# A change to a kernel

A Trainium2 kernel in raw Bass. Each change is traced through the code before it is run; then its result is given, and at the end why.

## The inputs

From the reference program:

~~~python
kernel_name = 'mk_xattn_ffn_d1_seqx_r4_08d96b'
~~~

The reference program's inputs, by name, type and shape:

~~~text
x: float32 [16, 256, 256]
ctx_1024: float32 [16, 256, 256]
L0_xattn_w_q: float32 [256, 256]
L0_xattn_w_k: float32 [256, 256]
L0_xattn_w_v: float32 [256, 256]
L0_xattn_w_o: float32 [256, 256]
L0_ffn_q_node_w: float32 [15, 256]
L0_ffn_q_node_b: float32 [15]
L0_ffn_q_w1: float32 [16, 256, 64]
L0_ffn_q_b1: float32 [16, 64]
L0_ffn_q_w2: float32 [16, 64, 256]
L0_ffn_q_b2: float32 [16, 256]
L0_ffn_k_node_w: float32 [15, 256]
L0_ffn_k_node_b: float32 [15]
L0_ffn_k_w1: float32 [16, 256, 64]
L0_ffn_k_b1: float32 [16, 64]
L0_ffn_k_w2: float32 [16, 64, 256]
L0_ffn_k_b2: float32 [16, 256]
L0_ffn_v_node_w: float32 [15, 256]
L0_ffn_v_node_b: float32 [15]
L0_ffn_v_w1: float32 [16, 256, 64]
L0_ffn_v_b1: float32 [16, 64]
L0_ffn_v_w2: float32 [16, 64, 256]
L0_ffn_v_b2: float32 [16, 256]
~~~

## The kernel

This version passes the check below. Parts that the changes do not touch are left out, as marked.

~~~python
from contextlib import ExitStack
import concourse.bass as bass
import numpy as np
from concourse import mybir
FP, BF, FR, I32 = mybir.dt.float32, mybir.dt.bfloat16, mybir.dt.float32r, mybir.dt.int32
ALU, ACT, AX = mybir.AluOpType, mybir.ActivationFunctionType, mybir.AxisListType
P = 128
NB, S, D = 16, 256, 256
T = S // P
C = D // P
NH = 16
DK = D // NH
# ... lines 13 to 16 left out
TREES, LEAVES, NODES, HID = 3, 16, 15, 64
TL = TREES * LEAVES
RUN = P
NTOK = NB * S
BLOCKS = (NTOK - LEAVES) // RUN + LEAVES
BLOCKS += -BLOCKS % 8
ROWS = BLOCKS * RUN
EPS = 1e-5
NEG = -3.0e38
SC = DK ** -0.5
SC2 = D ** -0.5
# ... lines 28 to 33 stand in the diff
W2, B1 = C * HID, C * HID + D
WROW = B1 + 1
HORDER = [8 * c + 2 * g + par for c in range(C) for par in range(HQ) for g in range(4)]
def build(nc, x, ctxT, wqT, wkT, wvT, woT, nodeT, nodeb, leafw1, leafw2, out):
    ctx = ExitStack()
    scope = ExitStack()
    with ctx:
        def sb(name, shape, dt=FP, at=ctx):
            return at.enter_context(nc.sbuf_tensor(name, shape, dt))
        def sem(name):
            return ctx.enter_context(nc.semaphore(name))
        def sems(name, n=2):
            return [sem(f"{name}{i}") for i in range(n)]
        xs_dram = [nc.dram_tensor(f"xs_dram{t}", [ROWS, D], FP, kind="Internal").ap() for t in range(TREES)]
        parts_dram = [nc.dram_tensor(f"parts_dram{i}", [2, C, 2, P, S], FP, kind="Internal").ap() for i in range(2)]
        ys_dram = [nc.dram_tensor(f"ys_dram{t}", [ROWS, D], FP, kind="Internal").ap() for t in range(TREES)]
        x1_dram = nc.dram_tensor("x1_dram", [NTOK, D], FP, kind="Internal").ap()
        ident = sb("ident", [P, P])
        identb = sb("identb", [P, P], BF)
# ... lines 53 to 66 stand in the diff
        def at(name, shape, dt=FP):
            return sb(name, shape, dt, scope)
# ... lines 69 to 75 stand in the diff
        xn = [at(f"xn{i}", [P, T, D]) for i in range(2)]
        xnT = at("xnT", [P, C * S])
        q_hi, q_lo, k_hi, k_lo = ([at(f"{n}{i}", [P, C, S], FR) for i in range(2)]
# ... lines 79 to 81 left out
        vp = [at(f"vp{i}", [P, T, NH, 32]) for i in range(2)]
        pt = at("pt", [P, NH, 384])
        mneg = [at(f"mneg{i}", [P, T, NH]) for i in range(2)]
        m_hi, m_lo = at("m_hi", [NH, S], FR), at("m_lo", [NH, S], FR)
        nd = [at(f"nd{i}", [P, C * S]) for i in range(HQ)]
        rden = [at(f"rden{i}", [P, T * C * 4]) for i in range(HQ)]
# ... lines 88 to 94 stand in the diff
        ve1, ve2, rs1, rs2 = (at(n, [P, T]) for n in ("ve1", "ve2", "rs1", "rs2"))
        mhalf = at("mhalf", [P, T])
        sc = at("sc", [P, T, TREES * NODES])
# ... lines 98 to 124 stand in the diff
        prT = [sb(f"prT{i}", [P, T, S]) for i in range(2)]
        m2, mb2, sum2, rsum2 = ([sb(f"{n}{i}", [P, T]) for i in range(2)]
                                for n in ("m2", "mb2", "sum2", "rsum2"))
        x1r = [sb(f"x1r{i}", [P, T, D]) for i in range(U)]
        res = [sb(f"res{i}", [P, T, D]) for i in range(U)]
# ... lines 130 to 152 stand in the diff
        q_in, k_in = sem("q_in"), sem("k_in")
        qk_in, v_in = sems("qk_in", U), sems("v_in", U)
        (idx_cp, tq_ps, qT_sb, tk_ps, kT_sb, s2_ps, m2_sb, mb2_sb, e2_sb, rs2_sb, pT_ps, pT_sb, o_ps,
         res_sb) = (sem(n) for n in ("idx_cp tq_ps qT_sb tk_ps kT_sb s2_ps m2_sb mb2_sb e2_sb rs2_sb "
                                     "pT_ps pT_sb o_ps res_sb").split())
        x1r_in, r_out = sems("x1r_in", U), sems("r_out", U)
        def ge(eng, semaphore, value):
            if not isinstance(value, int) or value > 0:
# ... lines 161 to 182 stand in the diff
        def _(sp):
            def load_x(b, s):
                ge(sp, xn_done, T * (b - 1))
                sp.dma_start(xt[s][:], x[bass.ds(b * S, S), :].rearrange("(t p) d -> p t d", p=P)).then_inc(x_in[s], 16)
            def load_c(b, s):
                ge(sp, v_ps, b - 1)
                sp.dma_start(ct[s][:], ctxT[bass.ds(b * D, D), :].rearrange("(c p) k -> p c k", p=P)).then_inc(c_in[s], 16)
# ... lines 190 to 192 left out
            def unload(b, n, s, m):
# ... lines 194 to 199 left out
                for r, part in enumerate((hi, lo)):
                    sp.dma_start(parts_dram[s][m, :, r].rearrange("c p k -> p c k"), part[s][:].bitcast(FP)).then_inc(unloaded[s], 16)
            def stack(b, s, r, ms=(0, 1)):
# ... lines 203 to 206 left out
                    return parts_dram[s][m, c, r0:r1].rearrange("r (d h e) k -> (r d) h e k", h=4, e=HQ)[:, :, par, :]
                for m, full, at_row, src in ((0, q4, 0, rows(0, 0, 2)), (0, q4, 2, rows(0, 1, 2)), (0, q4, 3, rows(0, 0, 1)),
                                             (1, k4, 0, rows(1, 0, 2)), (1, k4, 2, rows(1, 0, 2))):
# ... lines 210 to 216 stand in the diff
                    stack(b + 1, 1 - u, 2)
                if has(b, 1):
# ... lines 219 to 229 stand in the diff
                    ge(sp, x1_sb, b - 1)
                    sp.dma_start(x1_dram[bass.ds((b - 2) * S, S), :].rearrange("(t p) d -> p t d", p=P),
                                 x1[u][:]).then_inc(x1_out[u], 16)
                if has(b, 2):
                    sp.wait_ge(unloaded[u], 64 * (n + 1) + 32)
                    unload(b + 2, n + 1, u, 1)
                    stack(b + 2, u, 0, ms=(0,))
                    sp.wait_ge(unloaded[u], 64 * (n + 2))
                    stack(b + 2, u, 0, ms=(1,))
                if has(b, 3) and not early:
                    load_c(b + 3, 1 - u)
                if has(b, 2):
                    stack(b + 2, u, 1)
# ... lines 243 to 259 stand in the diff
                g = i * UP + w
                ge(sp, xbT_ps, g + 1 - UP)
                sp.dma_start(xb[w][:], pair_rows(xs_dram[tree], g - tree * PAIRB)).then_inc(xb_in[w], 16)
            def store_pair(tree, i, w):
                g = i * UP + w
                sp.wait_ge(y_sb, g + 1)
# ... lines 266 to 280 stand in the diff
                return ap[bass.ds(b * S, S), :].rearrange("(t p) d -> p t d", p=P)
            def load_qk(i, u):
# ... lines 283 to 285 left out
                for dst, src in ((qr, q_all), (kr, k_all)):
                    sp.dma_start(dst[u][:].rearrange("p t d -> p (t d)"),
                                 src[:, bass.ds(b, 1), :].rearrange("p o n -> p (o n)")).then_inc(qk_in[u], 16)
# ... lines 289 to 306 left out
                    load_x1r(i, u)
            for u in range(U):
# ... lines 309 to 315 stand in the diff
            def project(ps, w, actT):
# ... lines 317 to 321 left out
            def scores(b, n, u, j):
# ... lines 323 to 329 left out
                for e in range(2):
                    last = mm(S_BANKS[:, e, P:S + P], identb[:], mask2[:], start=False, stop=True)
                last.then_inc(s_ps, 1)
# ... lines 333 to 339 stand in the diff
                    t, ps, q, k = 2 * p + e, ST_BANKS[:, e, :], q4[u], k4[u]
                    mm(ps[:, 0:S], k[0:KM, t, 0:P], q[0:KM, t, :], start=True, stop=True)
                    last = mm(ps[:, S:S + P], k[0:KM, t, P:S], q[0:KM, t, P:S], start=True, stop=True)
# ... lines 343 to 365 left out
            def step(b, n, u):
                for j in range(PAIRS):
# ... lines 368 to 390 left out
                    if j == 2 and has(b, -3):
# ... lines 392 to 398 left out
                        mm(G6[:, 256:256 + TL], onesb[:], o[:, TL:2 * TL], start=False, stop=True
                           ).then_inc(rank_ps, 1)
                    if j == 3 and has(b, 2):
# ... lines 402 to 404 left out
                        project(G7, wk, lambda c: ct[u][:, c, :]).then_inc(k_ps, 1)
                    if j == 3 and has(b, -1):
# ... lines 407 to 419 stand in the diff
                        pe.wait_ge(kh_sb, upto(b, 2))
                        pe.wait_ge(kl_sb, upto(b, 2))
# ... lines 422 to 452 left out
                    if j == 7 and has(b, 3):
# ... lines 454 to 457 left out
                        for t in range(T):
                            for c in range(C):
                                last = nc.tensor.transpose(G6[:, c * S + t * P:c * S + t * P + P],
                                                           xn[1 - u][:, t, c * P:c * P + P], ident[:])
# ... lines 462 to 468 stand in the diff
                pe.wait_ge(xb_in[u], 16 * (i + 1))
# ... lines 470 to 564 left out
        def _(act):
# ... lines 566 to 575 left out
            def step(b, n, u):
                for j in range(PAIRS):
                    if j == 0 and has(b, 2):
                        act.wait_ge(xnT_ps, b + 3)
                        ge(act, q_ps, b + 2)
                        nc.scalar.copy(xnT[:], G6[:]).then_inc(xnT_sb, 1)
                    if j == 2 and has(b, 2):
                        act.wait_ge(q_ps, b + 3)
                        ge(act, unloaded[u], 64 * (n + 1))
                        nc.scalar.copy(q_hi[u][:].rearrange("p c k -> p (c k)"), G7[:]).then_inc(qh_sb, 1)
                    if j == 3 and has(b, -1):
                        weighed(b, 0)
                    if j == 7 and has(b, -1):
                        act.wait_ge(aT_ps, b)
                        ge(act, wo_ps, b - 1)
                        nc.scalar.copy(aT[:], W_BANKS[1][:]).then_inc(aT_sb, 1)
# ... lines 592 to 601 stand in the diff
                        act.wait_ge(xn2T_ps, b - 1)
                        ge(act, node_ps, b - 2)
                        nc.scalar.copy(xn2T[:], G6[:]).then_inc(xn2T_sb, 1)
                    if j == 6 and has(b, 1):
                        act.wait_ge(v_ps, b + 2)
                        ge(act, pv_ps, 4 * b)
                        nc.scalar.copy(vp[1 - u][:].rearrange("p t h c -> p (t h) c")[:, :, 0:DK],
                                       G7[:].rearrange("p (m c) -> p m c", c=DK)).then_inc(v_sb, 1)
                    if j >= LAG and has(b, 0):
                        exps(b, j - LAG)
                    if j < LAG and has(b, -1):
                        exps(b - 1, j + PAIRS - LAG)
                    if j == 1 and has(b, 0):
                        act.wait_ge(mh_sb, b + 1)
                        act.wait_ge(ml_sb, b + 1)
                        ge(act, st_ps, PAIRS * (b - 1))
                        act.dma_start(q4[u][KS:KS + 1, :, :].bitcast(FP), m_hi[:].bitcast(FP)).then_inc(m_row, 16)
                        act.dma_start(q4[u][KS + 1:KS + 2, :, :].bitcast(FP), m_lo[:].bitcast(FP)).then_inc(m_row, 16)
            for dst, src in ((wq, wqT), (wk, wkT), (wv, wvT), (wo, woT)):
                act.dma_start(dst[:], src.rearrange("(c p) n -> p c n", p=P)).then_inc(weights, 16)
# ... lines 622 to 628 stand in the diff
                act.wait_ge(xbT_ps, g + 1)
                ge(act, h_ps, g - 1)
                nc.scalar.copy(xbT[u % 2][:].rearrange("p c e k -> p (c e k)"), banks[u % 2][:]).then_inc(xbT_sb, 1)
# ... lines 632 to 684 left out
        def _(v):
# ... lines 686 to 731 left out
            def step(b, n, u):
                for j in range(PAIRS):
# ... lines 734 to 739 left out
                    if has(b, 1):
# ... lines 741 to 743 left out
                        for t, cols in ((1, slice(0, S)), (0, slice(S, S + P))):
                            last = nc.vector.tensor_reduce(mneg[1 - u][:, t, 2 * j:2 * j + 2], S_BANKS[:, :, cols],
                                                           axis=AX.X, op=ALU.max, negate=True)
# ... lines 747 to 749 left out
                    if j == 0 and has(b, 0):
                        v.wait_ge(mT_ps, b + 1)
                        ge(v, m_row, 32 * b)
                        nc.vector.tensor_copy(m_hi[:], G6[0:NH, 0:S]).then_inc(mh_sb, 1)
                        v.wait_ge(mh_sb, b + 1)
                        nc.vector.tensor_tensor(m_lo[:], G6[0:NH, 0:S], m_hi[:].bitcast(FP), ALU.subtract).then_inc(ml_sb, 1)
                    if j == 2 and has(b, 2):
                        low_part(b, u, q_hi, q_lo, qh_sb, ql_sb)
# ... lines 758 to 769 stand in the diff
                        low_part(b, u, k_hi, k_lo, kh_sb, kl_sb)
                    if j == 4 and has(b, -1):
# ... lines 772 to 778 stand in the diff
                nc.vector.tensor_tensor(sc[:], G6[:, 0:128].rearrange("p (t m) -> p t m", t=T)[:, :, 0:TREES * NODES],
                                        ndb[:], ALU.add).then_inc(sc_sb, 1)
                v.wait_ge(sc_sb, b - 1)
                scr = sc[:].rearrange("p t (r m) -> p (t r) m", m=NODES)
                nc.vector.tensor_scalar(g2[:, :, :, 1], scr, 0.0, None, ALU.is_ge).then_inc(g_step, 1)
                nc.vector.tensor_scalar(g2[:, :, :, 0], scr, 0.0, None, ALU.is_lt).then_inc(g_step, 1)
                v.wait_ge(g_step, 2 * (b - 1))
                R = T * TREES
                src = g2[:, :, 0, :]
                for lvl, (dst, done) in enumerate(((l2[:], lvl2), (l3[:], lvl3),
# ... lines 789 to 857 stand in the diff
            v.wait_ge(hT_pad, 4)
            for u in range(2):
# ... lines 860 to 881 stand in the diff
                ge(v, s2_ps, b - 1)
# ... lines 883 to 921 left out
            finals(NB // U - 1, False)
# ... lines 923 to 933 stand in the diff
            pool.affine_select(out=m2v, in_=m2v, compare_op=ALU.is_ge, fill=NEG, base=0,
# ... lines 935 to 943 stand in the diff
                apart(gp)
                pool.tensor_scalar(ve[:], mv[:, :, 1], EPS, None, ALU.add).then_inc(var_sem, 1)
                gp.wait_ge(var_sem, b + 1)
                pool.tensor_tensor(rs[:], ve[:], mhalf[:], ALU.pow).then_inc(rstd_sem, 1)
            def select(b, p):
                gp.wait_ge(exp_sb, PAIRS * b + p + 1)
                apart(gp)
                for cols in (slice(0, P), slice(S, S + P)):
                    dg = pt[:, 2 * p:2 * p + 2, cols]
# ... lines 953 to 960 stand in the diff
                        rsqrt(b + 3, aggr1, mv1, ve1, var1, rs1, rstd1, (xn_done, T * (b + 3)))
                    if j >= LAG and has(b, 0):
# ... lines 963 to 992 stand in the diff
                    gp.indirect_dma_start(rows_all[:, t // T, (t % T) * D:(t % T) * D + D], None, ys_dram[tree],
                                          bass.IndirectOffsetOnAxis(ap=place[:, m:m + 1], axis=0)).then_inc(done, 16)
            for s in range(UP):
                gp.wait_ge(y_out[s], 16 * TREES * PAIRB // UP)
            def gather(i, u):
# ... lines 998 to 1000 left out
                pool.tensor_copy(pidx[u][:], place[:, bass.ds(b * T * TREES, T * TREES)]).then_inc(idx_cp, 1)
# ... lines 1002 to 1013 left out
def kernel(**a):
# ... lines 1015 to 1019 left out
    leafw1 = f["w1"].reshape(TREES, LEAVES, C, P, HID).transpose(0, 3, 1, 2, 4).reshape(TREES, P, LEAVES, C * HID)
    leafw2 = np.zeros((TREES, HID + 1, LEAVES, D + 1), np.float32)
# ... lines 1022 to 1042 left out
~~~

## The check

Each version is built for the chip and then run in the instruction-level simulator with its race detector on. The run must end, and the outputs must be finite and agree with the reference within bounds. A version can fail by a data race, a semaphore race, a deadlock, NaN or inf, wrong values, a read of memory that it has not written, or a refusal by the build. The simulator fills memory that was never written with NaN and refuses most reads of bytes that still belong to an earlier tile.

## Change 1, to the kernel above

~~~diff
--- before.py
+++ after.py
@@ -28,6 +28,9 @@
 PAIRS = NH // 2
 STACKS = 5
 LAG = 3
+RING = 3
+NAL = 22
+PIECES = 4
 U = 4
 UP = 4
 PAIRB = BLOCKS // 2
@@ -53,14 +56,23 @@
         mask2 = sb("mask2", [P, 2 * P], BF)
         trib = sb("trib", [P, P], BF)
         onesb = sb("onesb", [P, P], BF)
-        xn2 = sb("xn2", [P, NB, T * D])
-        onehot = sb("onehot", [P, NB, T * TL], BF)
-        rank = sb("rank", [P, NB, T * TREES])
-        count = sb("count", [P, TL])
-        PAD = LEAVES // 2
-        run = [sb(f"run{i}", [P, TREES, PAD + LEAVES]) for i in range(5)]
-        count_i = [sb(f"count_i{i}", [P, TREES, LEAVES], I32) for i in range(3)]
+        xn2s = [sb(f"xn2s{i}", [P, T, D]) for i in range(RING)]
+        wl0 = sb("wl0", [P, LEAVES, WROW])
         place = sb("place", [P, NB * T * TREES], I32)
+        cnt = [sb(f"cnt{i}", [P, TL]) for i in range(2)]
+        cnt_i = sb("cnt_i", [P, TL], I32)
+        pages = [sb(f"pages{i}", [P, TL], I32) for i in range(2)]
+        ends = [sb(f"ends{i}", [P, TL]) for i in range(2)]
+        shift = [sb(f"shift{i}", [P, TL]) for i in range(2)]
+        smask, lidx, npg, npsum, first, moved, delta, dstep, inside0, inside1, owner, owned = (
+            sb(n, [P, TL]) for n in ("smask", "lidx", "npg", "npsum", "first", "moved", "delta", "dstep",
+                                     "inside0", "inside1", "owner", "owned"))
+        pgno_i, lidx_i = sb("pgno_i", [P, 1], I32), sb("lidx_i", [P, TL], I32)
+        pgno = sb("pgno", [P, 1])
+        rk, over, jump, base, row, own = (sb(n, [P, T, TL]) for n in ("rk", "over", "jump", "base", "row", "own"))
+        placef = sb("placef", [P, T * TREES])
+        leafcol = sb("leafcol", [P, TREES])
+        leafdiag = sb("leafdiag", [P, TREES, BLOCKS], BF)
         blockleaf = sb("blockleaf", [P, TREES * BLOCKS], I32)
         pairs = [ctx.enter_context(nc.psum_tensor(f"banks{i}", [P, 2, 512], FP)) for i in range(4)]
         banks = [pairs[i // 2][:, i % 2, :] for i in range(8)]
@@ -69,7 +81,6 @@
         wq, wk, wv, wo = (at(n, [P, C, D]) for n in ("wq", "wk", "wv", "wo"))
         ndT = at("ndT", [P, C, TREES * NODES])
         ndb = at("ndb", [P, T, TREES * NODES])
-        zero = at("zero", [P, D])
         xt = [at(f"xt{i}", [P, T, D]) for i in range(2)]
         ct = [at(f"ct{i}", [P, C, S]) for i in range(2)]
         xr = [at(f"xr{i}", [P, T, D]) for i in range(2)]
@@ -88,7 +99,6 @@
         arow = at("arow", [P, T, D])
         aT = at("aT", [P, C * S])
         x1 = [at(f"x1{i}", [P, T, D]) for i in range(2)]
-        xn2s = [at(f"xn2s{i}", [P, T, D]) for i in range(2)]
         xn2T = at("xn2T", [P, C * S])
         st1, st2 = at("st1", [P, T, 6]), at("st2", [P, T, 6])
         mv1, mv2 = at("mv1", [P, T, 2]), at("mv2", [P, T, 2])
@@ -98,27 +108,17 @@
         g2 = at("g2", [P, T * TREES, NODES, 2])
         l2, l3 = at("l2", [P, T * TREES, 4]), at("l3", [P, T * TREES, 8])
         oh = [at(f"oh{i}", [P, T * TREES * LEAVES], BF) for i in range(2)]
-        rk = at("rk", [P, T, TL])
-        rp = at("rp", [P, T, TL])
         scope.close()
         wb = [sb(f"wb{i}", [P, 2, WROW]) for i in range(UP)]
         xb = [sb(f"xb{i}", [P, 2, D]) for i in range(UP)]
         xbT = [sb(f"xbT{i}", [P, C, 2, P]) for i in range(2)]
         hT = [[sb(f"hT{i}_{e}", [P, P]) for e in range(2)] for i in range(2)]
         yb = [sb(f"yb{i}", [P, 2, D]) for i in range(UP)]
-        iota_i = sb("iota_i", [P, BLOCKS], I32)
-        q_all = sb("q_all", [P, NB, T * D])
+        q_all, k_all = (sb(n, [P, NB, T * D]) for n in ("q_all", "k_all"))
         ffn = ExitStack()
-        wl = sb("wl", [P, TL, WROW], FP, ffn)
-        iota_b = sb("iota_b", [P, BLOCKS], FP, ffn)
-        offs = sb("offs", [P, TREES, LEAVES], FP, ffn)
-        tmp_p = sb("tmp_p", [P, NB * T, TL], FP, ffn)
-        placef = sb("placef", [P, NB * T, TREES], FP, ffn)
-        cmp_b = sb("cmp_b", [P, TREES, BLOCKS, LEAVES], FP, ffn)
-        leaff = sb("leaff", [P, TREES * BLOCKS], FP, ffn)
+        wl = [wl0] + [sb(f"wl{t}", [P, LEAVES, WROW], FP, ffn) for t in range(1, TREES)]
         ffn.close()
         pidx = [sb(f"pidx{i}", [P, T * TREES], I32) for i in range(U)]
-        k_all = xn2
         qr, kr, vr = ([sb(f"{n}{i}", [P, T, D]) for i in range(U)] for n in ("qr", "kr", "vr"))
         qT, kT = ([sb(f"{n}{i}", [P, C * S]) for i in range(2)] for n in ("qT", "kT"))
         pr = [sb(f"pr{i}", [P, T, S]) for i in range(2)]
@@ -130,23 +130,23 @@
         consts, weights = sem("consts"), sem("weights")
         wt_late, w_pad = sems("wt_late", TREES), sem("w_pad")
         x_in, c_in, xr_in = sems("x_in"), sems("c_in"), sems("xr_in")
-        zeroed = sem("zeroed")
         (stats1, aggr1, var1, rstd1, xn_done, xnT_ps, xnT_sb, q_ps, qh_sb, ql_sb, k_ps, kh_sb, kl_sb,
          v_ps, v_sb, s_ps, max_sb, mT_ps, mh_sb, ml_sb, st_ps, exp_sb, sel_sb, pv_ps, nd_sb, ndT_ps, rden_sb, a_sb, aT_ps, aT_sb,
-         wo_ps, x1_sb, stats2, aggr2, var2, rstd2, xn2_sb, xn2_kept, xn2T_ps, xn2T_sb, node_ps, sc_sb,
-         g_step, lvl2, lvl3, oh_sb, oh_kept, rank_ps, rk_sb, rp_sb, rank_kept, count_up) = (
+         wo_ps, x1_sb, stats2, aggr2, var2, rstd2, xn2_sb, xn2T_ps, xn2T_sb, node_ps, sc_sb,
+         g_step, lvl2, lvl3, oh_sb, rank_ps, alloc, alloc_const) = (
             sem(n) for n in
             ("stats1 aggr1 var1 rstd1 xn_done xnT_ps xnT_sb q_ps qh_sb ql_sb k_ps kh_sb kl_sb "
              "v_ps v_sb s_ps max_sb mT_ps mh_sb ml_sb st_ps exp_sb sel_sb pv_ps nd_sb ndT_ps rden_sb a_sb aT_ps aT_sb "
-             "wo_ps x1_sb stats2 aggr2 var2 rstd2 xn2_sb xn2_kept xn2T_ps xn2T_sb node_ps sc_sb "
-             "g_step lvl2 lvl3 oh_sb oh_kept rank_ps rk_sb rp_sb rank_kept count_up").split())
+             "wo_ps x1_sb stats2 aggr2 var2 rstd2 xn2_sb xn2T_ps xn2T_sb node_ps sc_sb "
+             "g_step lvl2 lvl3 oh_sb rank_ps alloc alloc_const").split())
         stacked = [sems(f"stacked_r{r}_") for r in range(4)]
         unloaded = sems("unloaded")
         passed = sem("passed")
         m_row, k_ones = sem("m_row"), sem("k_ones")
         x1_out = sems("x1_out")
-        route, iotas, placed, leaves = sem("route"), sem("iotas"), sem("placed"), sem("leaves")
-        scat = sems("scat", TREES)
+        owned_sb, leafcol_sb, leafdiag_sb, leaf_ps, leaves = (
+            sem(n) for n in "owned_sb leafcol_sb leafdiag_sb leaf_ps leaves".split())
+        scat = [sems(f"scat{t}_", RING) for t in range(TREES)]
         (xbT_ps, xbT_sb, h_ps, h_sb, y_ps, y_sb, w_cp, hT_one, hT_pad) = (
             sem(n) for n in "xbT_ps xbT_sb h_ps h_sb y_ps y_sb w_cp hT_one hT_pad".split())
         xb_in, y_out = sems("xb_in", UP), sems("y_out", UP)
@@ -161,22 +161,21 @@
                 eng.wait_ge(semaphore, value)
         def apart(eng):
             eng.sem_inc(passed)
-        def pipeline(step, eng):
-            for b in range(-3, 6):
+        def pipeline(step):
+            for b in range(-3, NB + 3):
                 step(b, b // 2, b % 2)
-            with eng.Fori(3, NB // 2 - 2) as i:
-                for u in range(2):
-                    step(i * 2 + u, i, u)
-            for b in range(NB - 4, NB + 3):
-                step(b, b // 2, b % 2)
+        def al(m, k):
+            return NAL * m + k
+        def scattered(eng, tree, m):
+            eng.wait_ge(scat[tree][m % RING], 16 * T * (m // RING + 1))
         def has(b, k):
-            return not isinstance(b, int) or 0 <= b + k < NB
+            return 0 <= b + k < NB
         def upto(b, k):
-            return min(b + k + 1, NB) if isinstance(b, int) else b + (k + 1)
+            return min(b + k + 1, NB)
         def ge_edge(eng, semaphore, b, k):
-            if isinstance(b, int):
-                ge(eng, semaphore, upto(b, k))
-        NCONST = 17
+            ge(eng, semaphore, upto(b, k))
+        NCONST = 11
+        NALC = 11
         S_BANKS, ST_BANKS, W_BANKS, G6, G7 = pairs[0], pairs[1], banks[4:6], banks[6], banks[7]
         block = ctx.enter_context(nc.Block())
         @block.sync
@@ -210,7 +209,11 @@
                     if m in ms:
                         sp.dma_start(full[s][DK * at_row:DK * at_row + src.shape[0], hs, :].bitcast(FP), src).then_inc(stacked[r][s], 16)
             def step(b, n, u):
-                early = isinstance(b, int) and b == -3
+                early = b == -3
+                if b == 0:
+                    sp.dma_start(wl0[:, :, 0:W2], leafw1[0]).then_inc(wt_late[0], 16)
+                    sp.wait_ge(w_pad, 1)
+                    sp.dma_start(wl0[0:HID + 1, :, W2:WROW], leafw2[0]).then_inc(wt_late[0], 16)
                 if has(b, 3) and not early:
                     load_x(b + 3, 1 - u)
                 if has(b, 1):
@@ -219,11 +222,6 @@
                     stack(b + 1, 1 - u, 3)
                 if has(b, 2):
                     unload(b + 2, n + 1, u, 0)
-                if has(b, 1):
-                    k = ROWS // NB
-                    for tree in range(TREES):
-                        sp.dma_start(xs_dram[tree][bass.ds((b + 1) * k, k), :].rearrange("(p r) d -> p r d", p=P),
-                                     zero[:].unsqueeze(1).to_broadcast([P, k // P, D])).then_inc(zeroed, 16)
                 if has(b, -1):
                     load_xr(b - 1, 1 - u)
                 if has(b, -2):
@@ -243,17 +241,14 @@
             load_x(0, 0)
             load_c(0, 0)
             sp.wait_ge(consts, NCONST)
-            pipeline(step, sp)
-            sp.wait_ge(count_up, NB)
-            sp.wait_ge(xn2_kept, NB)
+            pipeline(step)
             for s in range(2):
                 sp.wait_ge(x1_out[s], 16 * (NB // 2))
-            sp.wait_ge(zeroed, 16 * NB * TREES)
-            for t in range(TREES):
-                ts = slice(t * LEAVES, (t + 1) * LEAVES)
-                sp.dma_start(wl[:, ts, 0:W2], leafw1[t]).then_inc(wt_late[t], 16)
+            def load_table(t, k):
+                ls = slice(k * LEAVES // PIECES, (k + 1) * LEAVES // PIECES)
+                sp.dma_start(wl[t][:, ls, 0:W2], leafw1[t, :, ls, :]).then_inc(wt_late[t], 16)
                 sp.wait_ge(w_pad, t + 1)
-                sp.dma_start(wl[0:HID + 1, ts, W2:WROW], leafw2[t]).then_inc(wt_late[t], 16)
+                sp.dma_start(wl[t][0:HID + 1, ls, W2:WROW], leafw2[t, :, ls, :]).then_inc(wt_late[t], 16)
             def pair_rows(ap, g):
                 return ap[bass.ds(g * 2 * RUN, 2 * RUN), :].rearrange("(o p) d -> p o d", p=P)
             def load_pair(tree, i, w):
@@ -266,15 +261,16 @@
                 sp.dma_start(pair_rows(ys_dram[tree], g - tree * PAIRB), yb[w][:]).then_inc(y_out[w], 16)
             K = PAIRB // UP
             for tree in range(TREES):
-                sp.wait_ge(scat[tree], 16 * NB * T)
-                for w in range(UP):
-                    load_pair(tree, tree * K, w)
-                    if tree > 0:
-                        store_pair(tree - 1, tree * K - 1, w)
-                with sp.Fori(tree * K + 1, (tree + 1) * K) as i:
+                for m in range(NB - RING, NB):
+                    scattered(sp, tree, m)
+                for i in range(tree * K, tree * K + K):
                     for w in range(UP):
                         load_pair(tree, i, w)
-                        store_pair(tree, i - 1, w)
+                        if i > 0:
+                            store_pair((i - 1) // K, i - 1, w)
+                        if tree == 0 and i > 0 and w % 2 == 1 and (i - 1) * UP // 2 + w // 2 < 2 * PIECES:
+                            k = (i - 1) * UP // 2 + w // 2
+                            load_table(1 + k // PIECES, k % PIECES)
             for w in range(UP):
                 store_pair(TREES - 1, TREES * K - 1, w)
             def rows(ap, b):
@@ -309,7 +305,6 @@
                 store_final(NB // U - 1, u)
             for u in range(U):
                 sp.wait_ge(r_out[u], 16 * (NB // U))
-            sp.wait_ge(zeroed, 16 * NB * TREES)
         @block.tensor
         def _(pe):
             mm = nc.tensor.matmul
@@ -333,7 +328,7 @@
             def scores_T(b, u, p):
                 if p == 0:
                     pe.wait_ge(m_row, 32 * (b + 1))
-                    if isinstance(b, int) and b in (0, 1):
+                    if b in (0, 1):
                         pe.wait_ge(k_ones, b + 1)
                 ge(pe, exp_sb, PAIRS * b + p)
                 for e in range(2):
@@ -407,13 +402,13 @@
                         rows_of(b, 0)
                     if j == 4 and has(b, -2):
                         pe.wait_ge(xn2_sb, T * (b - 1))
-                        ge(pe, rk_sb, upto(b, -3))
-                        ge(pe, count_up, upto(b, -3))
+                        if has(b, -3):
+                            pe.wait_ge(alloc, al(b - 3, 3))
                         ge_edge(pe, ml_sb, b, 0)
                         for t in range(T):
                             for c in range(C):
                                 last = nc.tensor.transpose(G6[:, c * S + t * P:c * S + t * P + P],
-                                                           xn2s[u][:, t, c * P:c * P + P], ident[:])
+                                                           xn2s[(b - 2) % RING][:, t, c * P:c * P + P], ident[:])
                         last.then_inc(xn2T_ps, 1)
                     if j == 5 and has(b, 1):
                         pe.wait_ge(c_in[1 - u], 16 * (n + 1 + u))
@@ -462,7 +457,11 @@
                         last.then_inc(xnT_ps, 1)
             pe.wait_ge(consts, NCONST)
             pe.wait_ge(weights, 16 * 7)
-            pipeline(step, pe)
+            pipeline(step)
+            pe.wait_ge(leafdiag_sb, TREES)
+            pe.wait_ge(x1_sb, NB)
+            mm(G7[:, 0:TREES * BLOCKS], onesb[:], leafdiag[:].rearrange("p r b -> p (r b)"),
+               start=True, stop=True).then_inc(leaf_ps, 1)
             G = TREES * PAIRB
             def block_T(i, u):
                 g = i * UP + u
@@ -592,10 +591,6 @@
                     if j == 4 and has(b, 2):
                         act.wait_ge(k_ps, b + 3)
                         nc.scalar.copy(k_hi[u][:].rearrange("p c k -> p (c k)"), G7[:]).then_inc(kh_sb, 1)
-                    if j == 4 and has(b, -2):
-                        act.wait_ge(xn2_sb, T * (b - 1))
-                        nc.scalar.copy(xn2[:, bass.ds(b - 2, 1), :],
-                                       xn2s[u][:].rearrange("p t d -> p (t d)")).then_inc(xn2_kept, 1)
                     if j == 5 and has(b, -1):
                         weighed(b, 1)
                     if j == 5 and has(b, -2):
@@ -622,7 +617,7 @@
             act.dma_start(ndT[:], nodeT.rearrange("(c p) n -> p c n", p=P)).then_inc(weights, 16)
             for t in range(T):
                 act.dma_start(ndb[:, t, :], nodeb.to_broadcast([P, TREES * NODES])).then_inc(weights, 16)
-            pipeline(step, act)
+            pipeline(step)
             act.wait_ge(hT_one, 4)
             def copy_xT(i, u):
                 g = i * UP + u
@@ -758,12 +753,14 @@
                     if j == 2 and has(b, -2):
                         v.wait_ge(rstd2, b - 1)
                         ge(v, xn2T_ps, b - 3)
-                        ge(v, xn2_kept, b - 3)
+                        if b - 2 >= RING:
+                            for r in range(TREES):
+                                scattered(v, r, b - 2 - RING)
                         for t in range(T):
-                            nc.vector.tensor_scalar(xn2s[u][:, t, :], x1[u][:, t, :], mv2[:, t, 0:1],
+                            nc.vector.tensor_scalar(xn2s[(b - 2) % RING][:, t, :], x1[u][:, t, :], mv2[:, t, 0:1],
                                                     rs2[:, t:t + 1], ALU.subtract, ALU.mult).then_inc(xn2_sb, 1)
-                    if j == 3 and has(b, -3):
-                        ranks(b, n, u)
+                    if j >= 3 and has(b, -3):
+                        allocate(b - 3, j)
                     if j == 3 and has(b, 3):
                         norm_in(b + 3, n + 1 + u, 1 - u)
                     if j == 4 and has(b, 2):
@@ -772,7 +769,7 @@
                         divide(b, 0)
                     if j == 5 and has(b, 3):
                         norm_out(b + 3, 1 - u)
-                    if j == 5 and isinstance(b, int) and b in (-3, -2):
+                    if j == 5 and b in (-3, -2):
                         nc.vector.memset(k4[b + 3][KS:KM, :, :].bitcast(FP), 1.0).then_inc(k_ones, 1)
             def tree(b, n, u):
                 v.wait_ge(node_ps, b - 1)
@@ -789,69 +786,86 @@
                                                    (oh[u][:].rearrange("p (r l) -> p r l", l=LEAVES), oh_sb))):
                     m = 2 << lvl
                     if done is oh_sb:
-                        ge(v, oh_kept, b - 3)
                         ge(v, rank_ps, b - 3)
-                        ge(v, rp_sb, b - 3)
+                        if b >= 4:
+                            v.wait_ge(alloc, al(b - 4, 18))
                     nc.vector.tensor_tensor(dst.rearrange("p r (m e) -> p r m e", e=2),
                                             src.unsqueeze(3).to_broadcast([P, R, m, 2]),
                                             g2[:, :, m - 1:2 * m - 1, :], ALU.mult).then_inc(done, 1)
                     if done is not oh_sb:
                         v.wait_ge(done, b - 1)
                     src = dst
-            def ranks(b, n, u):
-                v.wait_ge(rank_ps, b - 2)
-                ge(v, count_up, b - 3)
-                ge(v, oh_sb, b - 2)
-                nc.vector.tensor_tensor(rk[:], G6[:, 128:256].rearrange("p (t m) -> p t m", t=T)[:, :, 0:TL],
-                                        count[:].unsqueeze(1).to_broadcast([P, T, TL]), ALU.add).then_inc(rk_sb, 1)
-                v.wait_ge(rk_sb, b - 2)
-                nc.vector.tensor_tensor(rp[:].rearrange("p t m -> p (t m)"), rk[:].rearrange("p t m -> p (t m)"),
-                                        oh[1 - u][:], ALU.mult).then_inc(rp_sb, 1)
-                nc.vector.tensor_tensor(count[:], count[:], G6[:, 256:256 + TL], ALU.add).then_inc(count_up, 1)
-                v.wait_ge(rp_sb, b - 2)
-                nc.vector.tensor_reduce(rank[:, bass.ds(b - 3, 1), :], rp[:].rearrange("p t (r l) -> p (t r) l", l=LEAVES),
-                                        axis=AX.X, op=ALU.add).then_inc(rank_kept, 1)
-                nc.vector.tensor_copy(onehot[:, bass.ds(b - 3, 1), :], oh[1 - u][:]).then_inc(oh_kept, 1)
+            def allocate(m, j):
+                s = m % 2
+                tt, ts, stt = nc.vector.tensor_tensor, nc.vector.tensor_scalar, nc.vector.scalar_tensor_tensor
+                def by_half(tile):
+                    return tile[:].unsqueeze(1).to_broadcast([P, T, TL])
+                if j == 3:
+                    if m == 0:
+                        v.wait_ge(alloc_const, NALC)
+                    v.wait_ge(rank_ps, m + 1)
+                    ge(v, alloc, al(m, 0))
+                    tt(rk[:], G6[:, 128:256].rearrange("p (t m) -> p t m", t=T)[:, :, 0:TL], by_half(cnt[s]),
+                       ALU.add).then_inc(alloc, 1)
+                    stt(cnt_i[:], G6[:, 256:256 + TL], float(RUN - 1), cnt[s][:], ALU.add, ALU.add).then_inc(alloc, 1)
+                    tt(cnt[1 - s][:], G6[:, 256:256 + TL], cnt[s][:], ALU.add).then_inc(alloc, 1)
+                if j == 4:
+                    v.wait_ge(alloc, al(m, 2))
+                    ts(pages[1 - s][:], cnt_i[:], RUN.bit_length() - 1, None, ALU.logical_shift_right).then_inc(alloc, 1)
+                    stt(over[:], rk[:], 1.0 / RUN, by_half(pages[s]), ALU.mult, ALU.is_ge).then_inc(alloc, 1)
+                    v.wait_ge(alloc, al(m, 4))
+                    tt(npg[:], pages[1 - s][:], pages[s][:], ALU.subtract).then_inc(alloc, 1)
+                    v.wait_ge(alloc, al(m, 6))
+                    nc.vector.tensor_tensor_scan(npsum[:], smask[:], npg[:], 0.0, ALU.mult, ALU.add).then_inc(alloc, 1)
+                if j == 5:
+                    v.wait_ge(alloc, al(m, 7))
+                    last = ends[s][:].rearrange("p (r l) -> p r l", l=LEAVES)[:, :, LEAVES - 1:LEAVES]
+                    tt(ends[1 - s][:].rearrange("p (r l) -> p r l", l=LEAVES), npsum[:].rearrange("p (r l) -> p r l", l=LEAVES),
+                       last.to_broadcast([P, TREES, LEAVES]), ALU.add).then_inc(alloc, 1)
+                    v.wait_ge(alloc, al(m, 8))
+                    tt(first[:], ends[1 - s][:], npg[:], ALU.subtract).then_inc(alloc, 1)
+                    v.wait_ge(alloc, al(m, 9))
+                    tt(moved[:], first[:], pages[s][:], ALU.subtract).then_inc(alloc, 1)
+                    v.wait_ge(alloc, al(m, 10))
+                    tt(delta[:], moved[:], shift[s][:], ALU.subtract).then_inc(alloc, 1)
+                if j == 6:
+                    v.wait_ge(alloc, al(m, 11))
+                    tt(jump[:], over[:], by_half(delta), ALU.mult).then_inc(alloc, 1)
+                    stt(dstep[:], npg[:], 0.0, delta[:], ALU.is_gt, ALU.mult).then_inc(alloc, 1)
+                    v.wait_ge(alloc, al(m, 12))
+                    tt(base[:], jump[:], by_half(shift[s]), ALU.add).then_inc(alloc, 1)
+                    v.wait_ge(alloc, al(m, 13))
+                    tt(shift[1 - s][:], shift[s][:], dstep[:], ALU.add).then_inc(alloc, 1)
+                    v.wait_ge(alloc, al(m, 14))
+                    stt(row[:], base[:], float(RUN), rk[:], ALU.mult, ALU.add).then_inc(alloc, 1)
+                    ts(inside0[:], first[:], pgno[:, 0:1], None, ALU.is_le).then_inc(alloc, 1)
+                    v.wait_ge(alloc, al(m, 16))
+                    tt(own[:].rearrange("p t m -> p (t m)"), row[:].rearrange("p t m -> p (t m)"), oh[s][:],
+                       ALU.mult).then_inc(alloc, 1)
+                    v.wait_ge(alloc, al(m, 17))
+                    stt(inside1[:], ends[1 - s][:], pgno[:, 0:1], inside0[:], ALU.is_gt, ALU.mult).then_inc(alloc, 1)
+                    v.wait_ge(alloc, al(m, 18))
+                    nc.vector.tensor_reduce(placef[:],
+                                            own[:].rearrange("p t (r l) -> p (t r) l", l=LEAVES),
+                                            axis=AX.X, op=ALU.add).then_inc(alloc, 1)
+                    v.wait_ge(alloc, al(m, 19))
+                    tt(owner[:], owner[:], inside1[:], ALU.add).then_inc(alloc, 1)
+                    v.wait_ge(alloc, al(m, 20))
+                    nc.vector.tensor_copy(place[:, m * T * TREES:(m + 1) * T * TREES], placef[:]).then_inc(alloc, 1)
             v.wait_ge(consts, NCONST)
             v.wait_ge(weights, 16 * 7)
-            pipeline(step, v)
-            steps = [0]
-            def done(ins):
-                steps[0] += 1
-                ins.then_inc(route, 1)
-                v.wait_ge(route, steps[0])
-            v.wait_ge(count_up, NB)
-            v.wait_ge(rank_kept, NB)
-            v.wait_ge(oh_kept, NB)
-            shift = RUN.bit_length() - 1
-            done(nc.vector.tensor_scalar(count_i[0][:].rearrange("p r l -> p (r l)"), count[:], float(RUN - 1), None, ALU.add))
-            done(nc.vector.tensor_scalar(count_i[1][:], count_i[0][:], shift, None, ALU.logical_shift_right))
-            done(nc.vector.tensor_scalar(count_i[2][:], count_i[1][:], shift, None, ALU.logical_shift_left))
-            done(nc.vector.tensor_copy(run[0][:, :, PAD:], count_i[2][:]))
-            for k in range(4):
-                w, a, o = 1 << k, run[k], run[k + 1]
-                done(nc.vector.tensor_tensor(o[:, :, PAD:], a[:, :, PAD:], a[:, :, PAD - w:PAD - w + LEAVES], ALU.add))
-            done(nc.vector.tensor_tensor(offs[:], run[4][:, :, PAD:], run[0][:, :, PAD:], ALU.subtract))
+            pipeline(step)
+            v.wait_ge(alloc, al(NB, 0))
+            nc.vector.tensor_tensor(owned[:], owner[:], lidx[:], ALU.mult).then_inc(owned_sb, 1)
+            v.wait_ge(owned_sb, 1)
+            nc.vector.tensor_reduce(leafcol[:], owned[:].rearrange("p (r l) -> p r l", l=LEAVES), axis=AX.X,
+                                    op=ALU.add).then_inc(leafcol_sb, 1)
+            v.wait_ge(leafcol_sb, 1)
             for r in range(TREES):
-                ls = slice(r * LEAVES, (r + 1) * LEAVES)
-                done(nc.vector.tensor_tensor(tmp_p[:, :, ls], onehot[:].rearrange("p b (t m) -> p (b t) m", t=T)[:, :, ls],
-                                             offs[:, r, :].unsqueeze(1).to_broadcast([P, NB * T, LEAVES]), ALU.mult))
-                done(nc.vector.tensor_reduce(placef[:, :, r], tmp_p[:, :, ls], axis=AX.X, op=ALU.add))
-                nc.vector.tensor_tensor(place[:].rearrange("p (t r) -> p t r", r=TREES)[:, :, r], placef[:, :, r],
-                                        rank[:].rearrange("p b (t r) -> p (b t) r", r=TREES)[:, :, r],
-                                        ALU.add).then_inc(placed, 1)
-            v.wait_ge(iotas, 1)
-            done(nc.vector.tensor_copy(iota_b[:], iota_i[:]))
-            for r in range(TREES):
-                last = nc.vector.tensor_tensor(cmp_b[:, r], iota_b[:].unsqueeze(2).to_broadcast([P, BLOCKS, LEAVES]),
-                                               run[4][:, r, PAD:].unsqueeze(1).to_broadcast([P, BLOCKS, LEAVES]), ALU.is_ge)
-                done(last)
-            done(nc.vector.tensor_reduce(leaff[:], cmp_b[:].rearrange("p r b l -> p (r b) l"), axis=AX.X, op=ALU.add))
-            for r in range(TREES):
-                bs = slice(r * BLOCKS, (r + 1) * BLOCKS)
-                last = nc.vector.tensor_scalar(blockleaf[:, bs], leaff[:, bs], float(LEAVES - 1), float(r * LEAVES),
-                                               ALU.min, ALU.add)
-            last.then_inc(leaves, 1)
+                nc.vector.tensor_scalar(leafdiag[:, r, :], ident[:, 0:BLOCKS], leafcol[:, r:r + 1], None,
+                                        ALU.mult).then_inc(leafdiag_sb, 1)
+            v.wait_ge(leaf_ps, 1)
+            nc.vector.tensor_copy(blockleaf[:], G7[:, 0:TREES * BLOCKS]).then_inc(leaves, 1)
             for u in range(2):
                 for e in range(2):
                     nc.vector.memset(hT[u][e][HID:P, :], 0.0).then_inc(hT_pad, 1)
@@ -860,22 +874,22 @@
                 for e in range(2):
                     nc.vector.memset(hT[u][e][HID:HID + 1, :], 1.0).then_inc(hT_one, 1)
             v.wait_ge(leaves, 1)
-            def take_weights(i, u):
+            def take_weights(tree, i, u):
                 g = i * UP + u
                 for e in range(2):
-                    leaf = v.value_load(blockleaf[0:1, bass.ds(2 * g + e, 1)], min_val=0, max_val=TL - 1)
+                    leaf = v.value_load(blockleaf[0:1, bass.ds(2 * g + e, 1)], min_val=0, max_val=LEAVES - 1)
                     if e == 0:
                         ge(v, y_ps, g - UP + 1)
-                    nc.vector.tensor_copy(wb[u][:, e, :], wl[:, bass.ds(leaf, 1), :].rearrange("p o n -> p (o n)")
+                    nc.vector.tensor_copy(wb[u][:, e, :], wl[tree][:, bass.ds(leaf, 1), :].rearrange("p o n -> p (o n)")
                                           ).then_inc(w_cp, 1)
             K = PAIRB // UP
             for tree in range(TREES):
-                v.wait_ge(wt_late[tree], 32)
+                v.wait_ge(wt_late[tree], 32 if tree == 0 else 32 * PIECES)
                 for u in range(UP):
-                    take_weights(tree * K, u)
+                    take_weights(tree, tree * K, u)
                 with v.Fori(tree * K + 1, (tree + 1) * K) as i:
                     for u in range(UP):
-                        take_weights(i, u)
+                        take_weights(tree, i, u)
             def copy_kT(i, u):
                 b = i * U + u
                 v.wait_ge(tk_ps, b + 1)
@@ -923,11 +937,10 @@
         @block.gpsimd
         def _(gp):
             pool = nc.gpsimd
-            for tile, value in ((ident, 0.0), (mask2, 0.0), (trib, 1.0), (onesb, 1.0), (mhalf, -0.5), (zero, 0.0),
-                                (count, 0.0), (vp[0], 1.0), (vp[1], 1.0), (run[0], 0.0), (run[1], 0.0),
-                                (run[2], 0.0), (run[3], 0.0)):
+            for tile, value in ((ident, 0.0), (mask2, 0.0), (trib, 1.0), (onesb, 1.0), (mhalf, -0.5),
+                                (vp[0], 1.0), (vp[1], 1.0)):
                 pool.memset(tile[:], value).then_inc(consts, 1)
-            gp.wait_ge(consts, 13)
+            gp.wait_ge(consts, 7)
             pool.affine_select(out=ident[:], in_=ident[:], compare_op=ALU.not_equal, fill=1.0, base=0,
                                pattern=[[-1, P]], channel_multiplier=1).then_inc(consts, 1)
             m2v = mask2[:].rearrange("p (e k) -> p e k", e=2)
@@ -935,9 +948,21 @@
                                pattern=[[0, 2], [-1, P]], channel_multiplier=1).then_inc(consts, 1)
             pool.affine_select(out=trib[:], in_=trib[:], compare_op=ALU.is_gt, fill=0.0, base=0,
                                pattern=[[1, P]], channel_multiplier=-1).then_inc(consts, 1)
-            gp.wait_ge(consts, 16)
+            gp.wait_ge(consts, 10)
             pool.tensor_copy(identb[:], ident[:]).then_inc(consts, 1)
             gp.wait_ge(consts, NCONST)
+            def late_consts():
+                for tile, value in ((cnt[0], 0.0), (pages[0], 0), (ends[0], 0.0), (shift[0], 0.0), (owner, 0.0), (smask, 1.0)):
+                    pool.memset(tile[:], value).then_inc(alloc_const, 1)
+                pool.iota(pgno_i[:], pattern=[[0, 1]], base=0, channel_multiplier=1).then_inc(alloc_const, 1)
+                pool.iota(lidx_i[:], pattern=[[0, TREES], [1, LEAVES]], base=0, channel_multiplier=0).then_inc(alloc_const, 1)
+                gp.wait_ge(alloc_const, 8)
+                pool.memset(smask[:].rearrange("p (r l) -> p r l", l=LEAVES)[:, :, 0:1], 0.0).then_inc(alloc_const, 1)
+                pool.tensor_copy(pgno[:], pgno_i[:]).then_inc(alloc_const, 1)
+                pool.tensor_copy(lidx[:], lidx_i[:]).then_inc(alloc_const, 1)
+                gp.wait_ge(alloc_const, 11)
+                pool.memset(wl0[HID:P, :, W2:WROW], 0.0).then_inc(w_pad, 1)
+                gp.wait_ge(w_pad, 1)
             def rsqrt(b, aggr, mv, ve, var_sem, rs, rstd_sem, prev_read):
                 gp.wait_ge(aggr, T * (b + 1))
                 ge(gp, *prev_read)
@@ -953,8 +978,18 @@
                     last = pool.affine_select(out=dg, in_=dg, compare_op=ALU.is_ge, fill=0.0, base=0,
                                               pattern=[[0, 2], [1, P]], channel_multiplier=-1)
                 last.then_inc(sel_sb, 1)
+            def scatter(m, tree):
+                gp.wait_ge(alloc, al(m, 22))
+                for t in range(T):
+                    k = (m * T + t) * TREES + tree
+                    gp.indirect_dma_start(xs_dram[tree], bass.IndirectOffsetOnAxis(ap=place[:, k:k + 1], axis=0),
+                                          xn2s[m % RING][:, t, :], None).then_inc(scat[tree][m % RING], 16)
             def step(b, n, u):
                 for j in range(PAIRS):
+                    if j == 7 and b == -2:
+                        late_consts()
+                    if j in (0, 2, 4) and has(b, -4):
+                        scatter(b - 4, j // 2)
                     if j == 1 and has(b, -2):
                         rsqrt(b - 2, aggr2, mv2, ve2, var2, rs2, rstd2, (xn2_sb, T * (b - 2)))
                     if j == 4 and has(b, 3):
@@ -963,30 +998,16 @@
                         select(b, j - LAG)
                     if j < LAG and has(b, -1):
                         select(b - 1, j + PAIRS - LAG)
-            pipeline(step, gp)
-            gp.wait_ge(count_up, NB)
+            pipeline(step)
+            for tree in range(TREES):
+                scatter(NB - 1, tree)
             for s in range(2):
                 gp.wait_ge(x1_out[s], 16 * (NB // 2))
-            pool.iota(iota_i[:], pattern=[[RUN, BLOCKS]], base=0, channel_multiplier=0).then_inc(iotas, 1)
-            gp.wait_ge(xn2_kept, NB)
-            gp.wait_ge(iotas, 1)
-            for t in range(TREES):
-                pool.memset(wl[HID:P, t * LEAVES:(t + 1) * LEAVES, W2:WROW], 0.0).then_inc(w_pad, 1)
-            gp.wait_ge(zeroed, 16 * NB * TREES)
-            def scatter(tree):
-                gp.wait_ge(placed, tree + 1)
-                for t in range(NB * T):
-                    k = t * TREES + tree
-                    gp.indirect_dma_start(xs_dram[tree], bass.IndirectOffsetOnAxis(ap=place[:, k:k + 1], axis=0),
-                                          xn2[:, t // T, (t % T) * D:(t % T) * D + D], None).then_inc(scat[tree], 16)
-            for tree in range(TREES):
-                scatter(tree)
+            for t in range(1, TREES):
+                pool.memset(wl[t][HID:P, :, W2:WROW], 0.0).then_inc(w_pad, 1)
             for tree, (rows_all, done) in enumerate(((q_all, q_in), (k_all, k_in))):
                 for s in range(UP):
                     gp.wait_ge(y_out[s], 16 * (tree + 1) * PAIRB // UP)
-                if rows_all is xn2:
-                    for s in range(TREES):
-                        gp.wait_ge(scat[s], 16 * NB * T)
                 for t in range(NB * T):
                     m = t * TREES + tree
                     gp.wait_ge(y_ps, (tree + 1) * PAIRB + t * (PAIRB - 2) // (NB * T))
~~~

### Trace

1. Diff, in order.
   - Constants RING=3, NAL=22, PIECES=4.
   - `xn2`, `onehot`, `rank`, `count`, `run` and `zero` go. A three-slot `xn2s`, a permanent `wl0` and the allocator tiles come in; `k_all` gets its own tile; `wl` becomes a list of three.
   - Semaphores `zeroed`, `xn2_kept`, `rk_sb`, `rp_sb`, `count_up`, `placed`, `iotas` and `route` go; `alloc`, `alloc_const`, `leaf_ps` and 3x3 `scat` come in.
   - `pipeline` is fully unrolled, b from -3 to 18.
   - SP: zeroing DMAs removed, `wl0` loaded at b=0, other tables loaded in pieces, pair loop unrolled.
   - PE: G6 guard uses `alloc`; a leaf matmul goes into G7.
   - ACT: the `xn2` copy is gone.
   - DVE: `allocate` replaces `ranks` and the sort.
   - Pool: `late_consts`, and scatter inside the pipeline.

2. Does the `alloc` count match NAL? j=3 makes 3 increments; j=4 pages, over, npg, npsum (4 to 7); j=5 ends, first, moved, delta (8 to 11); j=6 jump 12, dstep 13, base 14, shift 15, row 16, inside0 17, own 18, inside1 19, placef 20, owner 21, place 22. The total is 22.

3. Is each same-engine read after write waited for? `pages` waits al(m,2) for `cnt_i`; `npg` waits 4; scan waits 6; ends 7; first 8; moved 9; delta 10; jump and dstep 11; base 12 (jump); shift 13 (dstep); row 14 (base); own 16 (row); inside1 17; placef 18; owner 19; place 20. The Trainium skill's page on VectorE says the DRAIN does not make such a read safe, so each wait matters, and each is there.

4. Is the arithmetic right? `cnt_i` = old + new + 127, shifted by 7, is the page count. `over` tests rk/128 >= old pages, so only rows on new pages take `delta`. `shift` changes only where npg > 0. `row = base*128 + rk`. New pages are consecutive from `first`, and the scan restarts where `smask` is 0, at each tree's leaf 0. For m=0, with 20 tokens in leaf 3 and one page in each earlier leaf: pages 1, first 3, moved 3, rows 384 to 403. Correct.

5. G6: PE's rank result is read by increments 1 to 3. The overwriting transpose waits `alloc >= al(b-3, 3)`. At b=2 `has(b,-3)` is false and no rank result exists. At b=18 there is no transpose. Closed.

6. `oh[u]` for m=b-2 replaces m=b-4; `v.wait_ge(alloc, al(b - 4, 18))` covers its last read by `own`, and `rank_ps` covers PE.

7. `xn2s` ring: at b=5 (m=3) slot 0 is rewritten after `scattered(v, r, 0)`, 16*2*1=32 for each tree. Pool issues scatter(0) at b=4, and that needs al(0,22), reached by DVE in step 3. No cycle: Pool's step 4 needs nothing from DVE step 5. For m=15 the count is 16*2*6=192, from m=0,3,...,15. The waits of SP on m=13,14,15 cover the three slots completely: 160, 160, 192.

8. `scatter` itself waits only on `alloc` before Pool reads `xn2s`. Is the DVE write ordered? PE's xn2 transpose waits `xn2_sb`; node, oh and rank follow, and `allocate` waits `rank_ps`. The chain is transitive. `place` columns (m*T+t)*3+tree match `placef` in (t r) order.

9. `late_consts`: 6 memsets and 2 iotas give 8, then 3 more give 11 = NALC. DVE waits for 11 at m=0. SP at b=0 waits `w_pad` 1, which Pool raises at b=-2, j=7; Pool gets there on inputs that SP loaded at b=-2 or earlier. Partition 64 of `wl0` is zeroed before the `leafw2` DMA overwrites it.

10. Tables: k=(i-1)*2+w//2 runs 0 to 7 over i=1..4, two DMAs each, so 128 per tree, equal to `32 * PIECES`. The `wl[1]`, `wl[2]` bytes come from the closed scope; Pool's memset follows the last scatter's `alloc` wait and `x1_out`.

11. Leaf map: `leafcol` gives the leaf by page on partitions; `leafdiag` times ones gives blockleaf column b on every partition, 144 columns, within one bank. G7 is free after `x1_sb` NB, and later FFN weights wait for `leaves`. Values up to 15 are exact in bf16.

12. Space: new permanents total about 40 KB; wb to k_all about 100 KB; wl1 and wl2 about 49 KB, below 208 KiB.

13. The removed zeroing. It wrote every row of `xs_dram`: NB slices of ROWS/NB, for three trees. Which line writes those rows now? Only `scatter`, which puts 4096 token rows into each tree. BLOCKS is (4096-16)//128+16=47, rounded up to 48, so ROWS = 6144. Therefore 2048 rows of each `xs_dram[tree]` have no writer, on any data.

14. Are they read? `load_pair` runs g=0..23 for each tree, and `pair_rows` takes 256 consecutive rows: 24*256=6144, every row. Page 47 cannot be allocated at all: the sum of ceil(n/128) over 16 leaves is at most 47. So tree 0's g=23 reads at least 128 never-written rows, and partly filled pages give such rows earlier. No runtime count skips a page, and no memset of `xb` or DRAM replaces the zeroing.

15. Could this be harmless? The pad rows of `ys_dram` are never gathered, and after the transpose tokens are columns, so a value may stay in its own row. That protects the final outputs at best. The DMA still reads unwritten DRAM. The transpose's line is left out, so whether a NaN row spreads is not settled here. The Trainium skill does not say how a NaN passes it. The unwritten read itself does not depend on that.

16. Weighing: allocator, ring, tables and semaphores close. The one certain deviation is the read by `load_pair` of `xs_dram` rows that nothing writes any more, met on every schedule. The forecast is a failure as a read of never-written memory, with NaN on the way as its nearest other form. The remaining chance is that the simulator tolerates NaN rows that no output uses.

Verdict before the run: it reads memory that it has not written, or goes out of bounds (chance of passing: 36 in 100).

### Result

The version produced NaN or inf.

~~~text
NonfiniteError: xs_dram0 has 8960 nan elements, 13.671875%
~~~

## Trying a fix

Steps 13 and 14 found it: without zeroing, pad rows of `xs_dram0` keep the NaN fill. The 8960 elements are 35 rows of 256; 13.671875% makes the whole 65536, one 256-row load by `load_pair`. The zeroing must return, finished before the first scatter.

~~~diff
--- before.py
+++ after.py
@@ -82,4 +82,5 @@
         ndT = at("ndT", [P, C, TREES * NODES])
         ndb = at("ndb", [P, T, TREES * NODES])
+        zero = at("zero", [P, D])
         xt = [at(f"xt{i}", [P, T, D]) for i in range(2)]
         ct = [at(f"ct{i}", [P, C, S]) for i in range(2)]
@@ -131,4 +132,5 @@
         wt_late, w_pad = sems("wt_late", TREES), sem("w_pad")
         x_in, c_in, xr_in = sems("x_in"), sems("c_in"), sems("xr_in")
+        zeroed = sem("zeroed")
         (stats1, aggr1, var1, rstd1, xn_done, xnT_ps, xnT_sb, q_ps, qh_sb, ql_sb, k_ps, kh_sb, kl_sb,
          v_ps, v_sb, s_ps, max_sb, mT_ps, mh_sb, ml_sb, st_ps, exp_sb, sel_sb, pv_ps, nd_sb, ndT_ps, rden_sb, a_sb, aT_ps, aT_sb,
@@ -175,5 +177,5 @@
         def ge_edge(eng, semaphore, b, k):
             ge(eng, semaphore, upto(b, k))
-        NCONST = 11
+        NCONST = 12
         NALC = 11
         S_BANKS, ST_BANKS, W_BANKS, G6, G7 = pairs[0], pairs[1], banks[4:6], banks[6], banks[7]
@@ -242,7 +244,11 @@
             load_c(0, 0)
             sp.wait_ge(consts, NCONST)
+            for tree in range(TREES):
+                sp.dma_start(xs_dram[tree].rearrange("(p r) d -> p r d", p=P),
+                             zero[:].unsqueeze(1).to_broadcast([P, ROWS // P, D])).then_inc(zeroed, 16)
             pipeline(step)
             for s in range(2):
                 sp.wait_ge(x1_out[s], 16 * (NB // 2))
+            sp.wait_ge(zeroed, 16 * TREES)
             def load_table(t, k):
                 ls = slice(k * LEAVES // PIECES, (k + 1) * LEAVES // PIECES)
@@ -939,7 +945,7 @@
             pool = nc.gpsimd
             for tile, value in ((ident, 0.0), (mask2, 0.0), (trib, 1.0), (onesb, 1.0), (mhalf, -0.5),
-                                (vp[0], 1.0), (vp[1], 1.0)):
+                                (zero, 0.0), (vp[0], 1.0), (vp[1], 1.0)):
                 pool.memset(tile[:], value).then_inc(consts, 1)
-            gp.wait_ge(consts, 7)
+            gp.wait_ge(consts, 8)
             pool.affine_select(out=ident[:], in_=ident[:], compare_op=ALU.not_equal, fill=1.0, base=0,
                                pattern=[[-1, P]], channel_multiplier=1).then_inc(consts, 1)
@@ -949,5 +955,5 @@
             pool.affine_select(out=trib[:], in_=trib[:], compare_op=ALU.is_gt, fill=0.0, base=0,
                                pattern=[[1, P]], channel_multiplier=-1).then_inc(consts, 1)
-            gp.wait_ge(consts, 10)
+            gp.wait_ge(consts, 11)
             pool.tensor_copy(identb[:], ident[:]).then_inc(consts, 1)
             gp.wait_ge(consts, NCONST)
@@ -981,4 +987,6 @@
             def scatter(m, tree):
                 gp.wait_ge(alloc, al(m, 22))
+                if m == 0:
+                    gp.wait_ge(zeroed, 16 * TREES)
                 for t in range(T):
                     k = (m * T + t) * TREES + tree
~~~

Three DMAs write all 6144 rows of each `xs_dram`, and Pool waits for all 48 increments before any scatter, so token rows land after the zeros and pad rows stay finite. SP issues them before the pipeline, so no wait cycle arises. The constants count eight memsets, three selects and one copy: 12. `zero` takes 1 KiB of the scope. The remaining risk is a fault in the FFN phase that the first one hid. Chance of passing: 82 in 100.

The patched version passed the check.

The run confirms that zeros written ahead of the scatters cure the fault; the patched version was not run on a chip. It zeroes all 6144 rows of each tree, although only 2048 lack a token, and so gives back the whole of the removed zeroing, in three DMAs in place of 48. The first scatter now waits for the whole zeroing. SP's own `zeroed` wait repeats an order that `scattered` gives through Pool; no run tested that line alone.

## Why change 1 failed

The deciding rule is the check's: memory never written holds NaN, in DRAM too. Before the change, the zeroing covered every row, and Pool's wait on `zeroed` put it before the scatters.

On a chip (not run) the pad rows would hold leftovers. Pad rows of `ys_dram` are not gathered; whether a NaN row stays in its own column through the transpose is not settled here, so harm is open.

The trace in hindsight. The forecast of a failure was right, but not the form put first: the run reports NaN, which step 16 named only as the nearest other form. Steps 13 and 14 decided it. The result settles the doubt of steps 15 and 16: the check does not tolerate the pad rows, even where no output uses them. Step 14's partly filled pages fit the reported read, which has fewer unwritten rows than the 128 of page 47. Whether a NaN spreads through the transpose stays open. Step 8's chain and the later use of G7 in step 11 lean partly on left-out lines. The patched version leaves the allocator, the ring and the table pieces as they were, and it passed.

To carry over. When a change removes the initialisation of a buffer that later writes, such as a scatter, fill only in part, count the rows they write against the rows later loads read; under this check a padding row that a load reads needs a writer even if no output uses it.
